# A change to a kernel

A Trainium2 kernel in raw Bass. Each change is traced through the code before it is run; then its result is given, and at the end why.

## The inputs

From the reference program:

~~~python
kernel_name = 'mk_sandwich_d1_jaxref_r4_cb061b'
_drawn_inputs = setup_inputs
def setup_inputs(seed: int=0):
    np.random.seed(seed)
    _w = jnp.asarray
    def _L0_attn_setup():
        import jax, jax.numpy as jnp
        import numpy as np
        import math
        DIM = 256
        HEADS = 16
        HEAD_DIM = DIM // HEADS
        B, N = (1, 1024)
        key = jax.random.key(seed)
        k1, k2, k3, k4 = jax.random.split(key, 4)
        content = jax.random.normal(k1, (B, N, DIM), dtype=jnp.float32)
        Wq = jnp.eye(DIM, dtype=jnp.float32) + 0.02 * jax.random.normal(k2, (DIM, DIM), dtype=jnp.float32)
        Wk = jnp.eye(DIM, dtype=jnp.float32) + 0.02 * jax.random.normal(k3, (DIM, DIM), dtype=jnp.float32)
        Wv = jnp.eye(DIM, dtype=jnp.float32) + 0.02 * jax.random.normal(k4, (DIM, DIM), dtype=jnp.float32)
        return {'content': content, 'Wq': Wq, 'Wk': Wk, 'Wv': Wv}
    _L0_attn_in = _L0_attn_setup()
    def _L0_ffn_setup():
        import jax, jax.numpy as jnp
        import numpy as np
        B, S, D = (4, 512, 256)
        E, K = (8, 2)
        DFF = 4 * D
        key = jax.random.key(seed)
        k1, k2, k3, k4 = jax.random.split(key, 4)
        x = jax.random.normal(k1, (B, S, D), dtype=jnp.float32)
        router_w = jax.random.normal(k2, (D, E), dtype=jnp.float32) * (1.0 / np.sqrt(D))
        w_fc = jax.random.normal(k3, (E, D, DFF), dtype=jnp.float32) * (1.0 / np.sqrt(D))
        w_proj = jax.random.normal(k4, (E, DFF, D), dtype=jnp.float32) * (1.0 / np.sqrt(DFF))
        return {'x': x, 'router_w': router_w, 'w_fc': w_fc, 'w_proj': w_proj}
    _L0_ffn_in = _L0_ffn_setup()
    _d = {'L0_attn_content': _L0_attn_in['content'], 'L0_attn_Wq': _L0_attn_in['Wq'], 'L0_attn_Wk': _L0_attn_in['Wk'], 'L0_attn_Wv': _L0_attn_in['Wv'], 'L0_ffn_router_w': _L0_ffn_in['router_w'], 'L0_ffn_w_fc': _L0_ffn_in['w_fc'], 'L0_ffn_w_proj': _L0_ffn_in['w_proj']}
    _x0 = _d['L0_attn_content']
    _d['L0_attn_content'] = jax.random.normal(jax.random.fold_in(jax.random.key(seed), 1), (4, 1024, 256), dtype=_x0.dtype)
    del _x0
    return _d
def setup_inputs(seed=0):
    import zlib
    import numpy as np
    out = dict(_drawn_inputs(seed))
    spreads = {}
    factors = {}
    for name, (base, spread) in spreads.items():
        noise = np.random.default_rng([zlib.crc32(name.encode()), seed]).standard_normal(out[name].shape)
        drawn = base * np.exp(spread * noise) if base else spread * noise
        out[name] = jnp.asarray(drawn.astype(out[name].dtype))
    for name, factor in factors.items():
        out[name] = (out[name] * factor).astype(out[name].dtype)
    return out
~~~

## The kernel

This version passes the check below. Parts that the changes do not touch are left out, as marked.

~~~python
import concourse.bass as bass
from concourse import mybir
from contextlib import ExitStack
def sandwich(nc, x_d, wq_d, wk_d, wv_d, router_d, wfc_d, wproj_d, out_d):
    F32, BF16, I32, U32 = mybir.dt.float32, mybir.dt.bfloat16, mybir.dt.int32, mybir.dt.uint32
    ACT = mybir.ActivationFunctionType
    ALU = mybir.AluOpType
    AX = mybir.AxisListType
    ds = bass.ds
    P = 128
    NB, N, D = x_d.shape
    H, DH = 16, D // 16
    KC = D // P
    QT = N // P
    NH = NB * H
    TT = NB * QT
    E, _, FF = wfc_d.shape
    FC = FF // P
    TOPK = 2
    NT = TT * TOPK + E - 1
    REG = NB * N + P
    CT = 512
    TPC = CT // P
# ... lines 24 to 27 left out
    EPS = 1e-5
    WSTEP = KC * FF
    assert WSTEP == FC * D and CPB == 2 and N == 1024
    qk_d = nc.dram_tensor("qk_parts", [2, 3, NB * D, N], BF16, kind="Internal").ap()
    xs_d = nc.dram_tensor("expert_in", [E * REG, D], F32, kind="Internal").ap()
# ... lines 33 to 36 left out
    with ctx:
        def sb(name, shape, dt=F32):
            return ctx.enter_context(nc.sbuf_tensor(name, shape, dt))
        def sem(name):
            return ctx.enter_context(nc.semaphore(name))
        wfc = sb("wfc", [P, E * WSTEP])
        arena = sb("arena", [P, E * WSTEP])
        yx = sb("yx", [P, TT, D])
        x1 = sb("x1", [P, TT, D])
        KB = 256
        GH = 4
        NSL = 3
        VW = DH + 1
        GQK = GH * 2 * KB
        v_sb = arena[:, 0:NH * QT * DH]
        a0 = NH * QT * DH
        slots = [arena[:, a0:a0 + 2 * GQK], arena[:, a0 + 2 * GQK:a0 + 4 * GQK], wfc[:, 6 * WSTEP:8 * WSTEP]]
# ... lines 54 to 60 stand in the diff
        w0 += NET * GH * 512
        md_sb = [wfc[:, w0 + s * GH * P:w0 + (s + 1) * GH * P].rearrange("p (h q) -> p h q", h=GH) for s in range(NET)]
# ... lines 63 to 69 stand in the diff
            pa, pb = yx_f, x1_f
        else:
            pa = sb("pa", [P, 32 * KB])[:, :]
            pb = sb("pb", [P, 16 * KB])[:, :]
# ... lines 74 to 81 left out
        resid = [pb[:, o + s * CT:o + (s + 1) * CT] for s in range(2)]
        ident = sb("ident", [P, P])
        stats = sb("stats", [P, 2, TPC, 6])
# ... lines 85 to 90 stand in the diff
        den_u = sb("den_u", [P, NSL, GH, QT // 2])
        den_t = sb("den_t", [P, QT // 2, 4])
        mparts = sb("mparts", [P, 2, 3, QT], BF16)
        mres = sb("mres", [P, 2, QT])
        zero8 = sb("zero8", [P, QT])
        mT = sb("mT", [P, P], BF16)
        dmask = sb("dmask", [P, QT])
        identb = sb("identb", [P, P], BF16)
        warm = sb("warm", [P, 2])
        pause = sb("pause", [P, 1])
        causal = sb("causal", [P, P])
# ... lines 102 to 108 stand in the diff
        topi = rt[:, 2 * TE:2 * TE + TPC * 8].bitcast(U32).rearrange("p (t e) -> p t e", e=8)
        slot_e = rt[:, 3 * TE:4 * TE].rearrange("p (t e) -> p t e", e=E)
        slot_j = rt[:, 4 * TE:6 * TE].rearrange("p (j t e) -> p j t e", j=TOPK, e=E)
        choice = rt[:, 6 * TE:6 * TE + TPC * TOPK].rearrange("p (t j) -> p t j", j=TOPK)
        zero = rt[:, 256:256 + D]
        oh = rt[:, 512:512 + TOPK * TT * E].rearrange("p (j t e) -> p j t e", j=TOPK, e=E)
        oh_bf = sb("oh_bf", [P, TT, E], BF16)
# ... lines 116 to 118 left out
        lower = sb("lower", [P, P], BF16)
        ones = sb("ones", [P, P], BF16)
# ... lines 121 to 128 left out
        pos_in = sb("pos_in", [P, TOPK, TT], I32)
# ... lines 130 to 139 left out
        x2T = sb("x2T", [P, KC, CT])
# ... lines 141 to 158 left out
        ps = ctx.enter_context(nc.psum_tensor("ps", [P, 8, 512], F32))
        def bk(i):
            return ps[:, i, :]
        s_w = sem("s_w")
        s_ident = sem("s_ident")
        s_const = sem("s_const")
# ... lines 165 to 182 left out
        s_S = sem("s_S")
        s_max = sem("s_max")
        s_dt = sem("s_dt")
        s_sp = sem("s_sp")
# ... lines 187 to 189 left out
        s_vc = sem("s_vc")
        s_ST = sem("s_ST")
        s_expB = sem("s_expB")
        s_mask = sem("s_mask")
        s_pv = sem("s_pv")
        s_poz = sem("s_poz")
        s_poc = sem("s_poc")
        s_T4 = sem("s_T4")
        s_rc = sem("s_rc")
        s_norm = sem("s_norm")
        s_zero = sem("s_zero")
        s_xsz = sem("s_xsz")
        s_pad = sem("s_pad")
        s_xin = sem("s_xin")
# ... lines 204 to 213 stand in the diff
        s_x2t = sem("s_x2t")
        s_x2e = sem("s_x2e")
        s_lg = sem("s_lg")
# ... lines 217 to 219 left out
        s_oh = sem("s_oh")
        s_rank = sem("s_rank")
        s_rt = sem("s_rt")
        s_rp = sem("s_rp")
        s_pos = sem("s_pos")
        s_pos2 = sem("s_pos2")
        s_tab = sem("s_tab")
        s_sc = sem("s_sc")
# ... lines 228 to 245 left out
        s_warm = sem("s_warm")
        block = ctx.enter_context(nc.Block())
        U = GH * QT
        NGR = NH // GH
# ... lines 250 to 252 left out
        HQ = QT // 2
        HALVES = (1, 0)
        BURSTS = tuple((i, 1) for i in range(QT)) + tuple((i, 0) for i in range(HQ))
        NBU = len(BURSTS)
        NCH = (NBU + HQ) * GH
        LAG_M, LAG_E, LAG_B = 9, 10, 9
        NPC = 1
        def diagonal(b):
            i, hf = BURSTS[b]
            return hf == i // 4
        def upper(b):
            i, hf = BURSTS[b]
# ... lines 265 to 276 left out
        ends = [max(b for b in range(NBU) if BURSTS[b][1] == hf) for hf in HALVES]
        at_poc = [at_piece[NPC * b + NPC - 1] + 1 for b in ends]
        at_turn = [x + 2 for x in at_poc]
        at_norm = [x + 2 for x in at_turn]
# ... lines 281 to 292 left out
        def due(at, k):
            return [(n, x // U) for n, x in enumerate(at) if x % U == k]
# ... lines 295 to 297 left out
        def live(p, back):
            return not isinstance(p, int) or 0 <= p - back < NGR
# ... lines 300 to 302 left out
        M_BEFORE_PV = (GH + 1, 2 * GH)
        M_AFTER_NORM = (2, 2, 2, 3)
        for hl, x in enumerate(at_m):
# ... lines 306 to 311 stand in the diff
            if isinstance(v, int) and v <= 0:
                return
            eng.wait_ge(s, v)
        def groups(eng, body):
            for p in range(NSL):
                body(p, p)
            with eng.Fori(0, (NGR - 1 - NSL) // NSL) as r:
                for u in range(NSL):
                    body(NSL * r + (NSL + u), u)
            for p in range(NGR - 1, NGR + 2):
                body(p, p % NSL)
# ... lines 323 to 333 left out
        def _(sp):
# ... lines 335 to 373 left out
            sp.dma_start(x1[:, :, :], x_t).then_inc(s_xin, 16)
            wfc_v = wfc_d.rearrange("e (k p) f -> p (e k) f", p=P)
            wfc_s = wfc[:, :].rearrange("p (c f) -> p c f", f=FF)
            def load_wfc(c):
                sp.dma_start(wfc_s[:, c:c + 1, :], wfc_v[:, c:c + 1, :]).then_inc(s_wfc, 16)
            with sp.Fori(0, (NGR - 1 - NSL) // NSL) as r:
                for u in range(NSL):
                    sp.wait_ge(s_ST, NCH * (NSL * r + (u + 1)))
# ... lines 382 to 393 stand in the diff
                at = sp.value_load(pad[0:1, ds(e, 1)], min_val=0, max_val=E * REG - P)
                sp.dma_start(xs_d[ds(at, P), :], zero).then_inc(s_xsz, 16)
            def fetch(t, s):
                at = sp.value_load(row[0:1, ds(t, 1)], min_val=0, max_val=E * REG - P)
                sp.dma_start(xslot[s], xs_d[ds(at, P), :]).then_inc(s_xs[s], 16)
            sp.wait_ge(s_tab, 1)
            sp.wait_ge(s_xsz, 16 * E)
            sp.wait_ge(s_sc, 16 * TT * TOPK)
# ... lines 402 to 426 left out
        def _(pool):
# ... lines 428 to 433 left out
            pool.memset(dmask[:, :], 0.0).then_inc(s_const, 1)
            pool.memset(zero8[:, :], 0.0).then_inc(s_const, 1)
            for u in range(NSL):
                pool.memset(vh[u], 1.0).then_inc(s_const, 1)
            pool.wait_ge(s_const, 8 + NSL)
            for u in range(NSL):
                pool.memset(ks[u][MROW:MROW + MR], 1.0).then_inc(s_const, 1)
            pool.wait_ge(s_const, 8 + 2 * NSL)
# ... lines 442 to 447 stand in the diff
                      allow_small_or_imprecise_dtypes=True).then_inc(s_const, 1)
            pool.iota(thr[:, :], [[P, TT]], base=0, channel_multiplier=0,
                      allow_small_or_imprecise_dtypes=True).then_inc(s_const, 1)
            pool.iota(iota_t[:, :], [[1, NT]], base=0, channel_multiplier=0,
                      allow_small_or_imprecise_dtypes=True).then_inc(s_const, 1)
            pool.wait_ge(s_const, NCONST - 6)
# ... lines 454 to 469 left out
            def split(b, cc):
                for g in range(4):
                    n = 4 * (CPB * b + cc) + g
                    pool.wait_ge(s_p2, n + 1)
                    pool.tensor_tensor(parts[g][:, 2, :], resid[g % 2], parts[g][:, 1, :],
                                       ALU.subtract).then_inc(s_p3, 1)
            with pool.Fori(0, NB) as b:
# ... lines 477 to 482 stand in the diff
                        if not live(p, back):
                            continue
                        h, s = GH * (p - back) + hl, hl % 2
                        nm, parts_ = negmax[:, s, :], mparts[:, s]
                        pool.wait_ge(s_max, QT * h + QT)
                        wait_pos(pool, s_mtp, h - 1)
                        pool.tensor_tensor(parts_[:, 0, :], nm, zero8[:, :], ALU.add).then_inc(s_sp, 1)
# ... lines 490 to 513 left out
                    for b, back in due(at_mask, k):
                        if not live(p, back) or not diagonal(b):
                            continue
                        g = p - back
                        pool.wait_ge(s_expB, NCH * g + (chunk_of(b, GH - 1) + 1))
                        wait_pos(pool, s_pv, NBU * g + b - NET + 1)
                        q = upper(b) - P
# ... lines 521 to 548 stand in the diff
            for t in range(TT):
                if t >= NG:
                    pool.wait_ge(s_o, t - NG + 1)
                    pool.wait_ge(s_out[t % NG], 16 * (t // NG))
                for j in range(TOPK):
                    pool.indirect_dma_start(out=ct[t % NG][:, j, :], out_offset=None, in_=ys_d,
                                            in_offset=bass.IndirectOffsetOnAxis(ap=pos[:, j, t:t + 1], axis=0))\
                        .then_inc(s_g[t % NG], 16)
        @block.scalar
        def _(act):
# ... lines 559 to 567 left out
            def project(b, cc, nxt):
# ... lines 569 to 577 left out
                for j in range(2):
                    act.wait_ge(s_v, 2 * c + j + 1)
                    for t in range(2):
                        i = TPC * cc + 2 * j + t
                        dst = v_sb.rearrange("p (b h i d) -> p b h i d", b=NB, h=H, i=QT)[:, ds(b, 1), :, i, :]
                        ins = nc.scalar.copy(dst, bk(6 + j)[:, t * D:(t + 1) * D]
                                             .rearrange("p (b h d) -> p b h d", b=1, h=H))
                    ins.then_inc(s_ve, 1)
            root_c(0, 0)
            copy_xn(0, 0)
# ... lines 588 to 595 stand in the diff
                        h = GH * (p - back) + hl
                        act.wait_ge(s_mtp, h + 1)
                        wait_pos(act, s_ex, h)
                        nc.scalar.copy(mT[MROW:MROW + MR, :],
                                       bk(6 + HALVES[M_HALF[hl]])[MROW:MROW + MR, 0:P]).then_inc(s_mtc, 1)
                    for c, back in due(at_chunk, k):
                        if not live(p, back):
                            continue
                        g = p - back
                        act.wait_ge(s_ST, NCH * g + c + 1)
                        if is_corner(c):
                            hl, i = divmod(c // 4, HQ)
                            if c < 4:
                                wait_pos(act, s_dt, g - 2)
                            nc.scalar.activation(bk(ebank(c)), bk(ebank(c)), ACT.Exp,
                                                 accum_out=den_u[:, (u - back) % NSL, hl, i:i + 1]).then_inc(s_expB, 1)
                            continue
                        b, hl = divmod(3 * (c // 4) + c % 4, GH)
# ... lines 614 to 644 stand in the diff
            def mix(t):
                for hf in range(2):
                    act.wait_ge(s_fc, 2 * t + hf + 1)
                    wait_pos(act, s_ht, 2 * t)
                    nc.scalar.activation(hid[:, hf * 512:(hf + 1) * 512], bk(1 + hf), ACT.Gelu).then_inc(s_ge, 1)
                act.wait_ge(s_ht, 2 * t + 1)
                wait_pos(act, s_pr, t)
                nc.scalar.copy(hidT[:, 0:4, :], bk(3).rearrange("p (c t) -> p c t", c=4)).then_inc(s_hea, 1)
# ... lines 653 to 665 stand in the diff
            pe.wait_ge(s_w, 64)
            def turn(n, s):
                pe.wait_ge(s_xn, n + 1)
                for kc in range(KC):
                    wait_pos(pe, (s_xta, s_xtd)[kc], n)
# ... lines 671 to 699 left out
            def chunk(p, u, c, back):
# ... lines 701 to 710 left out
                i, hf = BURSTS[b]
# ... lines 712 to 716 left out
            def pieces(p, u, k):
                for n, back in due(at_piece, k):
# ... lines 719 to 732 left out
                    for n, (kind, q0, q1) in enumerate(segments(b, piece)):
                        if kind == "d":
                            pe.wait_ge(s_mask, NDG * g + sum(diagonal(x) for x in range(b + 1)))
                        for hl in range(GH):
                            rows, lhs, rhs = {
                                "v": (VW, vh[v][:, hl, i, :], et[:, hl, q0:q1]),
                                "n": (VW, vone[:, :], et[:, hl, q0:q1]),
                                "d": (DH, vh[v][:, hl, i, 0:DH], md_sb[b % NET][:, hl, :])}[kind]
                            ins = nc.tensor.matmul(out[32 * hl:32 * hl + rows, q0:q1], lhs, rhs,
# ... lines 742 to 749 stand in the diff
                        hf = HALVES[j]
                        pe.wait_ge(s_poc, 2 * (p - back) + (j + 1))
                        for t in range(HQ):
                            ins = nc.tensor.transpose(bk(6 + hf)[:, t * P:(t + 1) * P],
                                                      po_sb[:, (HQ * hf + t) * P:(HQ * hf + t + 1) * P], ident[:, :])
                        ins.then_inc(s_T4, 1)
# ... lines 756 to 768 left out
                    for hl, back in due(at_m, k):
# ... lines 770 to 774 left out
                        wait_pos(pe, s_norm, 2 * past + (M_HALF[hl] + 1) if not isinstance(p, int) or past >= 0 else 0)
# ... lines 776 to 778 left out
                    for c, back in todo[1:]:
                        chunk(p, u, c, back)
            pe.wait_ge(s_poz, 1)
# ... lines 782 to 820 stand in the diff
            def transpose_x(t, s):
                pe.wait_ge(s_xs[s], 16 * (t // 2 + 1) if isinstance(t, int) else t * 8 + 8 * (2 - s))
                wait_pos(pe, s_me, t)
                for kc in range(KC):
                    ins = nc.tensor.transpose(bk(0)[:, kc * P:(kc + 1) * P], xslot[s][:, kc * P:(kc + 1) * P],
# ... lines 826 to 877 left out
        def _(dve):
            def ln_stats(src, s, n, s_chain, chain0, s_out_):
                for t in range(n):
                    nc.vector.bn_stats(stats[:, s, t, :], src[t]).then_inc(s_chain, 1)
                dve.wait_ge(s_chain, chain0 + n)
                nc.vector.memset(pause[:, :], 0.0)
                for t in range(n):
                    nc.vector.bn_aggr(mv[:, s, t, :], stats[:, s, t, :]).then_inc(s_chain, 1)
                dve.wait_ge(s_chain, chain0 + 2 * n)
                nc.vector.tensor_scalar(mv[:, s, 0:n, 1], mv[:, s, 0:n, 1], EPS, None, ALU.add).then_inc(s_out_, 1)
            def ln_apply(dst, src, s, n, s_chain, chain1):
                nc.vector.reciprocal(rstd[:, s, 0:n], std[:, s, 0:n]).then_inc(s_chain, 1)
                dve.wait_ge(s_chain, chain1)
                for t in range(n):
                    ins = nc.vector.tensor_scalar(dst[t], src[t], mv[:, s, t, 0:1], rstd[:, s, t:t + 1],
# ... lines 893 to 898 stand in the diff
            def apply_c(n, s):
                rows = [xc[s][:, t, :] for t in range(TPC)]
                dve.wait_ge(s_std, n + 1)
                ln_apply(rows, rows, s, TPC, s_bn, CH * (n + 1)).then_inc(s_xn, 1)
            def copy_xn(n, s):
                dve.wait_ge(s_xt, KC * (n + 1))
# ... lines 905 to 923 left out
            stats_c(0, 0, 16)
            apply_c(0, 0)
            copy_xn(0, 0)
# ... lines 927 to 985 stand in the diff
                dve.wait_ge(s_lg, g + 1)
                nc.vector.tensor_copy(lg, bk(2)[:, ds(g * TE, TE)].rearrange("p (t e) -> p t e", e=E)).then_inc(s_rt, 1)
                dve.wait_ge(s_rt, n + 1)
                nc.vector.memset(pause[:, :], 0.0)
                for t in range(TPC):
                    ins = nc.vector.max(top[:, t, :], lg[:, t, :])
                ins.then_inc(s_rt, 1)
                dve.wait_ge(s_rt, n + 2)
                nc.vector.memset(pause[:, :], 0.0)
                for t in range(TPC):
                    ins = nc.vector.max_index(topi[:, t, :], top[:, t, :], lg[:, t, :])
                ins.then_inc(s_rt, 1)
                nc.vector.tensor_tensor(gtmp[:, tiles], top[:, :, 1], top[:, :, 0], ALU.subtract).then_inc(s_d2, 1)
                dve.wait_ge(s_rt, n + 3)
                nc.vector.tensor_copy(choice, topi[:, :, 0:TOPK]).then_inc(s_rt, 1)
                dve.wait_ge(s_rt, n + 4)
                for j in range(TOPK):
                    ins = nc.vector.tensor_tensor(oh[:, j, tiles, :],
                                                  choice[:, :, j].unsqueeze(2).to_broadcast([P, TPC, E]),
                                                  iota_e[:, :].unsqueeze(1).to_broadcast([P, TPC, E]), ALU.is_equal)
                ins.then_inc(s_rt, 1)
                dve.wait_ge(s_rt, n + 5)
                nc.vector.tensor_tensor(oh_bf[:, tiles, :], oh[:, 0, tiles, :], oh[:, 1, tiles, :],
                                        ALU.add).then_inc(s_oh, 1)
            def place(g):
                tiles, n = ds(g * TPC, TPC), CRP * g
                dve.wait_ge(s_rank, g + 1)
                nc.vector.tensor_tensor(slot_e, rank[:, tiles, :], region[:, :].unsqueeze(1).to_broadcast([P, TPC, E]),
                                        ALU.add).then_inc(s_rp, 1)
                dve.wait_ge(s_rp, n + 1)
                for j in range(TOPK):
                    ins = nc.vector.tensor_tensor(slot_j[:, j], oh[:, j, tiles, :], slot_e, ALU.mult)
                ins.then_inc(s_rp, 1)
                dve.wait_ge(s_rp, n + 2)
                for j in range(TOPK):
                    ins = nc.vector.tensor_reduce(posf[:, j, tiles], slot_j[:, j], AX.X, ALU.add)
# ... lines 1022 to 1051 stand in the diff
                ins.then_inc(s_r, 1)
                dve.wait_ge(s_r, n_r[0])
            dve.wait_ge(s_rank, G)
            link(nc.vector.tensor_copy(cnt[:, :], rank[:, TT, :]))
# ... lines 1056 to 1184 left out
~~~

## The check

Each version is built for the chip and then run in the instruction-level simulator with its race detector on. The run must end, and the outputs must be finite and agree with the reference within bounds. A version can fail by a data race, a semaphore race, a deadlock, NaN or inf, wrong values, a read of memory that it has not written, or a refusal by the build. The simulator fills memory that was never written with NaN and refuses most reads of bytes that still belong to an earlier tile. The race detector takes semaphore waits and drains, with what follows from them, as order. Queue order serves between TensorE's matmuls and transposes, except in the row-tile case below; on another engine it does not order a compute instruction's write after an earlier compute instruction's read, whatever the distance. It also counts as data races, when nothing orders them, two engines on one PSUM bank and 32-partition quadrant, reads included; two matmuls from different row tiles of one tiling mode into one bank and quadrant; and two Pool instructions in which different Q7 cores both read or both write the same 16 partitions, the cores being counted from each operand's start partition. A wait on an engine's compute instruction covers its earlier compute instructions. Most reads of SBUF or PSUM bytes last written under another tensor's name are refused, padding included.

## Change 1, to the kernel above

~~~diff
--- before.py
+++ after.py
@@ -54,7 +54,7 @@
         assert a0 + 4 * GQK <= E * WSTEP and 2 * GQK == 2 * WSTEP
         qs = [sl[:, 0:GQK].bitcast(BF16).rearrange("p (h n) -> p h n", h=GH) for sl in slots]
         ks = [sl[:, GQK:2 * GQK].bitcast(BF16).rearrange("p (h n) -> p h n", h=GH) for sl in slots]
-        NET = 4
+        NET = 3
         w0 = 0
         et_sb = [wfc[:, w0 + s * GH * 512:w0 + (s + 1) * GH * 512].rearrange("p (h q) -> p h q", h=GH)
                  for s in range(NET)]
@@ -63,7 +63,9 @@
         w0 += NET * GH * P
         vh = [wfc[:, w0 + s * GH * QT * VW:w0 + (s + 1) * GH * QT * VW].rearrange("p (h i d) -> p h i d", h=GH, d=VW)
               for s in range(NSL)]
-        assert w0 + NSL * GH * QT * VW <= 6 * WSTEP
+        w0 += NSL * GH * QT * VW
+        po_sb = wfc[:, w0:w0 + N]
+        assert 4 * WSTEP <= w0 and w0 + N <= 6 * WSTEP
         yx_f = yx[:, :, :].rearrange("p t d -> p (t d)")
         x1_f = x1[:, :, :].rearrange("p t d -> p (t d)")
         if NB == 4:
@@ -85,6 +87,7 @@
         mv = sb("mv", [P, 2, TPC, 2])
         std = sb("std", [P, 2, TPC])
         rstd = sb("rstd", [P, 2, TPC])
+        mhalf = sb("mhalf", [P, TPC])
         negmax = sb("negmax", [P, 2, QT])
         vone = sb("vone", [P, VW])
         rden = sb("rden", [P, QT, 4])
@@ -102,7 +105,6 @@
         cst0 = sb("cst0", [P, 1])
         router = sb("router", [P, KC, E])
         rt = sb("rt", [P, N])
-        po_sb = rt[:, 0:N]
         TE = TPC * E
         lg = rt[:, 0:TE].rearrange("p (t e) -> p t e", e=E)
         top = rt[:, TE:TE + TPC * 8].rearrange("p (t e) -> p t e", e=8)
@@ -204,10 +206,10 @@
         s_wp = sem("s_wp")
         s_bny = sem("s_bny")
         s_vary = sem("s_vary")
-        s_stdy = sem("s_stdy")
+        s_rsy = sem("s_rsy")
         s_bnx = sem("s_bnx")
         s_varx = sem("s_varx")
-        s_stdx = sem("s_stdx")
+        s_rsx = sem("s_rsx")
         s_y2 = sem("s_y2")
         s_add = sem("s_add")
         s_x2 = sem("s_x2")
@@ -306,6 +308,24 @@
             j = M_HALF[hl]
             assert 0 < (x - at_norm[j]) % U < (pv0[j] - at_norm[j]) % U
             assert M_AFTER_NORM[hl] == (at_norm[j] + (x - at_norm[j]) % U) // U, (hl, (at_norm[j] + (x - at_norm[j]) % U) // U)
+        G = TT // TPC
+        LN_STEP, TAIL_END = 8, 49
+        at_stats = [LN_STEP * g + 1 for g in range(G)]
+        at_rs = [x + 2 for x in at_stats]
+        at_apply = [x + 4 for x in at_stats]
+        at_add = [x + 6 for x in at_stats]
+        at_turn_x = [x + LN_STEP + 6 for x in at_stats]
+        at_copy_x = [x + 1 for x in at_turn_x]
+        at_logits = [x + 2 for x in at_turn_x]
+        at_count = [x + 2 * LN_STEP + 6 for x in at_stats]
+        at_scatter = [3 * LN_STEP + 6 + n for n in range(G * TPC * TOPK)]
+        def in_tail(at):
+            return sum(x < TAIL_END for x in at)
+        def tail(at, p, k):
+            if not isinstance(p, int) or p < NGR:
+                return []
+            return [n for n, x in enumerate(at[:in_tail(at)]) if x == U * (p - NGR) + k]
+        assert in_tail(at_stats) == in_tail(at_apply) and in_tail(at_stats) * TPC <= TT - QT
         CRT, CRP = 5, 3
         NCONST = 26
         def wait_pos(eng, s, v):
@@ -382,12 +402,28 @@
                     load_group(NSL * r + (NSL + u), u)
             sp.wait_ge(s_ST, NCH * (NGR - NSL))
             load_group(NGR - 1, (NGR - 1) % NSL)
-            sp.wait_ge(s_pv, NBU * NGR)
-            for c in range(E * KC):
-                load_wfc(c)
-            for e in range(E):
+            def load_wproj(e):
                 sp.dma_start(arena[:, e * WSTEP:(e + 1) * WSTEP].rearrange("p (c d) -> p c d", c=FC),
                              wproj_d[e].rearrange("(c p) d -> p c d", p=P)).then_inc(s_wp, 16)
+            assert (NGR - 3) % NSL == 1 and (NGR - 2) % NSL == 2 and (NGR - 1) % NSL == 0 and a0 == 4 * WSTEP
+            sp.wait_ge(s_ST, NCH * (NGR - 2))
+            for e in (6, 7):
+                load_wproj(e)
+            sp.wait_ge(s_vc, NGR)
+            for e in range(4):
+                load_wproj(e)
+            sp.wait_ge(s_ST, NCH * (NGR - 1))
+            for c in range(6 * KC, 8 * KC):
+                load_wfc(c)
+            sp.wait_ge(s_ST, NCH * NGR)
+            for e in (4, 5):
+                load_wproj(e)
+            sp.wait_ge(s_pv, NBU * NGR)
+            for c in range(4 * KC):
+                load_wfc(c)
+            sp.wait_ge(s_T4, 2 * NGR)
+            for c in range(4 * KC, 6 * KC):
+                load_wfc(c)
             sp.wait_ge(s_pad, 1)
             sp.wait_ge(s_zero, 2)
             with sp.Fori(0, E) as e:
@@ -442,6 +478,8 @@
             pool.memset(vone[:, 0:DH], 0.0).then_inc(s_const, 1)
             pool.memset(vone[:, DH:VW], 1.0).then_inc(s_const, 1)
             pool.memset(cst0[:, :], 0.0).then_inc(s_zero, 1)
+            pool.memset(zero, 0.0).then_inc(s_zero, 1)
+            pool.memset(mhalf[:, :], -0.5).then_inc(s_zero, 1)
             pool.iota(iota_e[:, :], [[1, E]], base=0, channel_multiplier=0,
                       allow_small_or_imprecise_dtypes=True).then_inc(s_const, 1)
             pool.iota(region[:, :], [[REG, E]], base=0, channel_multiplier=0,
@@ -477,6 +515,29 @@
                 for cc in range(CPB):
                     split(b, cc)
             pool.wait_ge(s_const, NCONST)
+            def add_x1(g):
+                if g == 0:
+                    pool.wait_ge(s_xin, 16)
+                pool.wait_ge(s_y2, g + 1)
+                pool.tensor_tensor(x1[:, g * TPC:(g + 1) * TPC, :], x1[:, g * TPC:(g + 1) * TPC, :],
+                                   yx[:, g * TPC:(g + 1) * TPC, :], ALU.add).then_inc(s_add, 1)
+            def roots(g):
+                if g == 0:
+                    pool.wait_ge(s_zero, 3)
+                if g < G:
+                    pool.wait_ge(s_vary, g + 1)
+                    pool.tensor_tensor(rstd[:, 0, :], mv[:, 0, :, 1], mhalf[:, :], ALU.pow).then_inc(s_rsy, 1)
+                if g > 0:
+                    pool.wait_ge(s_varx, g)
+                    pool.tensor_tensor(rstd[:, 1, :], mv[:, 1, :, 1], mhalf[:, :], ALU.pow).then_inc(s_rsx, 1)
+            def scatter(n):
+                t, j = divmod(n, TOPK)
+                if n % (TPC * TOPK) == 0:
+                    pool.wait_ge(s_x2, t // TPC + 1)
+                    pool.wait_ge(s_pos, t // TPC + 1)
+                pool.indirect_dma_start(out=xs_d, in_=yx[:, t, :], in_offset=None,
+                                        out_offset=bass.IndirectOffsetOnAxis(ap=pos_in[:, j, t:t + 1], axis=0))\
+                    .then_inc(s_sc, 16)
             def body(p, u):
                 for k in range(U):
                     for hl, back in due(at_parts, k):
@@ -521,28 +582,24 @@
                         pool.tensor_tensor(md_sb[b % NET], et_sb[b % NET][:, :, q:q + P], causal[:, :].unsqueeze(1).to_broadcast([P, GH, P]),
                                            ALU.mult).then_inc(s_mask, 1)
                         pool.wait_ge(s_mask, NDG * g + sum(diagonal(x) for x in range(b + 1)))
+                    for g in tail(at_rs, p, k):
+                        roots(g)
+                    for g in tail(at_add, p, k):
+                        add_x1(g)
+                    for n in tail(at_scatter, p, k):
+                        scatter(n)
             groups(pool, body)
-            pool.wait_ge(s_xin, 16)
-            pool.wait_ge(s_norm, 2 * NGR)
-            pool.memset(zero, 0.0).then_inc(s_zero, 1)
-            def add_x1(g):
-                pool.wait_ge(s_y2, g + 1)
-                pool.tensor_tensor(x1[:, g * TPC:(g + 1) * TPC, :], x1[:, g * TPC:(g + 1) * TPC, :],
-                                   yx[:, g * TPC:(g + 1) * TPC, :], ALU.add).then_inc(s_add, 1)
-            def scatter(g):
-                pool.wait_ge(s_x2, g + 1)
-                pool.wait_ge(s_pos, g + 1)
-                for t in range(g * TPC, (g + 1) * TPC):
-                    for j in range(TOPK):
-                        pool.indirect_dma_start(out=xs_d, in_=yx[:, t, :], in_offset=None,
-                                                out_offset=bass.IndirectOffsetOnAxis(ap=pos_in[:, j, t:t + 1], axis=0))\
-                            .then_inc(s_sc, 16)
-            G = TT // TPC
-            for g in range(G + 3):
+            n0, per = in_tail(at_scatter), TPC * TOPK
+            for g in range(in_tail(at_add), G + 1):
+                for n in range(n0, (g - 3) * per):
+                    scatter(n)
+                n0 = (g - 3) * per
+                if g >= in_tail(at_rs):
+                    roots(g)
                 if g < G:
                     add_x1(g)
-                if g >= 3:
-                    scatter(g - 3)
+            for n in range(n0, G * per):
+                scatter(n)
             pool.wait_ge(s_pos2, 1)
             for s in range(2):
                 pool.wait_ge(s_ys[s], 16 * ((NT + 1 - s) // 2))
@@ -588,8 +645,14 @@
             chunk_steps(act, project)
             act.wait_ge(s_warm, 1)
             nc.scalar.activation(warm[:, 1:2], cst0[:, 0:1], ACT.Exp).then_inc(s_warm, 1)
+            def copy_x2(g):
+                for kc in range(KC):
+                    act.wait_ge(s_x2t, KC * g + kc + 1)
+                    nc.scalar.copy(x2T[:, kc, :], bk(kc)).then_inc(s_x2e, 1)
             def body(p, u):
                 for k in range(U):
+                    for g in tail(at_copy_x, p, k):
+                        copy_x2(g)
                     for hl, back in due(at_m, k):
                         if not live(p, back):
                             continue
@@ -614,31 +677,9 @@
                         wait_pos(act, s_pv, NBU * g + b - NET + 1)
                         nc.scalar.activation(et_sb[b % NET][:, hl, :], bk(ebank(c)), ACT.Exp).then_inc(s_expB, 1)
             groups(act, body)
+            for g in range(in_tail(at_copy_x), G):
+                copy_x2(g)
             act.wait_ge(s_warm, 2)
-            nc.scalar.activation(warm[:, 0:1], cst0[:, 0:1], ACT.Sqrt).then_inc(s_warm, 1)
-            def root_y(g):
-                act.wait_ge(s_vary, g + 1)
-                nc.scalar.activation(std[:, 0, :], mv[:, 0, :, 1], ACT.Sqrt).then_inc(s_stdy, 1)
-            def root_x(g):
-                act.wait_ge(s_varx, g + 1)
-                nc.scalar.activation(std[:, 1, :], mv[:, 1, :, 1], ACT.Sqrt).then_inc(s_stdx, 1)
-            def copy_x2(g):
-                for kc in range(KC):
-                    act.wait_ge(s_x2t, KC * g + kc + 1)
-                    nc.scalar.copy(x2T[:, kc, :], bk(kc)).then_inc(s_x2e, 1)
-            G = TT // TPC
-            root_y(0)
-            root_y(1)
-            root_x(0)
-            if G > 2:
-                with act.Fori(2, G) as g:
-                    root_y(g)
-                    root_x(g - 1)
-                    copy_x2(g - 2)
-            root_x(G - 1)
-            copy_x2(G - 2)
-            copy_x2(G - 1)
-            act.wait_ge(s_warm, 3)
             act.wait_ge(s_d2, TT // TPC)
             nc.scalar.activation(gtmp[:, :], gtmp[:, :], ACT.Exp).then_inc(s_ex2, 1)
             nc.scalar.activation(warm[:, 1:2], cst0[:, 0:1], ACT.Gelu).then_inc(s_warm, 1)
@@ -653,13 +694,13 @@
             mix(0)
             with act.Fori(1, NT) as t:
                 mix(t)
-            act.wait_ge(s_warm, 4)
+            act.wait_ge(s_warm, 3)
             nc.scalar.activation(warm[:, 0:1], cst0[:, 0:1], ACT.Sqrt).then_inc(s_warm, 1)
             with act.Fori(0, TT // 2) as q:
                 for s in range(2):
                     act.wait_ge(s_var3, 2 * q + s + 1)
                     nc.scalar.activation(std[:, s, 0:1], mv[:, s, 0, 1:2], ACT.Sqrt).then_inc(s_std3, 1)
-            act.wait_ge(s_warm, 5)
+            act.wait_ge(s_warm, 4)
         @block.tensor
         def _(pe):
             pe.wait_ge(s_ident, 1)
@@ -742,8 +783,43 @@
                                                    start=(i == 0 and piece == 0 and n == 0), stop=False, skip_group_check=True)
                     if piece == NPC - 1:
                         ins.then_inc(s_pv, 1)
+            def turn_x(g):
+                if g == 0:
+                    pe.wait_ge(s_max, QT * NH)
+                pe.wait_ge(s_x2, g + 1)
+                for kc in range(KC):
+                    wait_pos(pe, s_x2e, KC * g + kc - 1)
+                    for t in range(TPC):
+                        ins = nc.tensor.transpose(bk(kc)[:, t * P:(t + 1) * P],
+                                                  yx[:, g * TPC + t, kc * P:(kc + 1) * P], ident[:, :])
+                    ins.then_inc(s_x2t, 1)
+            def logits(g):
+                pe.wait_ge(s_x2e, KC * (g + 1))
+                for t in range(TPC):
+                    for kc in range(KC):
+                        ins = nc.tensor.matmul(bk(2)[:, (g * TPC + t) * E:(g * TPC + t + 1) * E],
+                                               x2T[:, kc, t * P:(t + 1) * P], router[:, kc, :],
+                                               start=(kc == 0), stop=(kc == KC - 1))
+                ins.then_inc(s_lg, 1)
+            rank = bk(3)[:, 0:(TT + 1) * E].rearrange("p (t e) -> p t e", e=E)
+            def count(g):
+                pe.wait_ge(s_oh, g + 1)
+                wait_pos(pe, s_rp, CRP * (g - 1) + 1 if g else 0)
+                nc.tensor.matmul(rank[:, g * TPC:(g + 1) * TPC, :], lower[:, :], oh_bf[:, g * TPC:(g + 1) * TPC, :],
+                                 start=(g == 0), stop=False, skip_group_check=True)
+                for t in range(g * TPC, (g + 1) * TPC):
+                    ins = nc.tensor.matmul(rank[:, t + 1:TT + 1, :], ones[:, :],
+                                           oh_bf[:, t, :].unsqueeze(1).to_broadcast([P, TT - t, E]),
+                                           start=False, stop=(t == TT - 1), skip_group_check=True)
+                ins.then_inc(s_rank, 1)
             def body(p, u):
                 for k in range(U):
+                    for g in tail(at_count, p, k):
+                        count(g)
+                    for g in tail(at_turn_x, p, k):
+                        turn_x(g)
+                    for g in tail(at_logits, p, k):
+                        logits(g)
                     for j, back in due(at_turn, k):
                         if not live(p, back):
                             continue
@@ -782,39 +858,14 @@
             pe.wait_ge(s_const, NCONST)
             groups(pe, body)
             pe.wait_ge(s_expB, NCH * NGR)
-            pe.wait_ge(s_max, QT * NH)
             pe.wait_ge(s_norm, 2 * NGR)
-            def route(g):
-                pe.wait_ge(s_x2, g + 1)
-                for kc in range(KC):
-                    wait_pos(pe, s_x2e, KC * g + kc - 1)
-                    for t in range(TPC):
-                        ins = nc.tensor.transpose(bk(kc)[:, t * P:(t + 1) * P],
-                                                  yx[:, g * TPC + t, kc * P:(kc + 1) * P], ident[:, :])
-                    ins.then_inc(s_x2t, 1)
-                pe.wait_ge(s_x2e, KC * (g + 1))
-                for t in range(TPC):
-                    for kc in range(KC):
-                        ins = nc.tensor.matmul(bk(2)[:, (g * TPC + t) * E:(g * TPC + t + 1) * E],
-                                               x2T[:, kc, t * P:(t + 1) * P], router[:, kc, :],
-                                               start=(kc == 0), stop=(kc == KC - 1))
-                ins.then_inc(s_lg, 1)
-            rank = bk(3)[:, 0:(TT + 1) * E].rearrange("p (t e) -> p t e", e=E)
-            def count(g):
-                pe.wait_ge(s_oh, g + 1)
-                wait_pos(pe, s_rp, CRP * (g - 1) + 1 if g else 0)
-                nc.tensor.matmul(rank[:, g * TPC:(g + 1) * TPC, :], lower[:, :], oh_bf[:, g * TPC:(g + 1) * TPC, :],
-                                 start=(g == 0), stop=False, skip_group_check=True)
-                for t in range(g * TPC, (g + 1) * TPC):
-                    ins = nc.tensor.matmul(rank[:, t + 1:TT + 1, :], ones[:, :],
-                                           oh_bf[:, t, :].unsqueeze(1).to_broadcast([P, TT - t, E]),
-                                           start=False, stop=(t == TT - 1), skip_group_check=True)
-                ins.then_inc(s_rank, 1)
-            G = TT // TPC
-            route(0)
-            for g in range(1, G):
-                count(g - 1)
-                route(g)
+            for g in range(in_tail(at_count), in_tail(at_logits)):
+                count(g)
+            for g in range(in_tail(at_logits), G):
+                turn_x(g)
+                logits(g)
+                if g > in_tail(at_logits):
+                    count(g - 1)
             count(G - 1)
             pe.wait_ge(s_tab, 1)
             pe.wait_ge(s_wfc, 16 * E * KC)
@@ -893,6 +944,20 @@
                                                   ALU.subtract, ALU.mult)
                 return ins
             CH = 2 * TPC + 1
+            def ln_bn(src, s, s_chain):
+                for t in range(TPC):
+                    nc.vector.bn_stats(stats[:, s, t, :], src[t]).then_inc(s_chain, 1)
+            def ln_aggr(s, s_chain):
+                for t in range(TPC):
+                    nc.vector.bn_aggr(mv[:, s, t, :], stats[:, s, t, :]).then_inc(s_chain, 1)
+            def ln_var(s, s_chain, chain0):
+                dve.wait_ge(s_chain, chain0 + 2 * TPC)
+                return nc.vector.tensor_scalar(mv[:, s, :, 1], mv[:, s, :, 1], EPS, None, ALU.add)
+            def ln_scale(dst, src, s):
+                for t in range(TPC):
+                    ins = nc.vector.tensor_scalar(dst[t], src[t], mv[:, s, t, 0:1], rstd[:, s, t:t + 1],
+                                                  ALU.subtract, ALU.mult)
+                return ins
             def stats_c(n, s, have):
                 dve.wait_ge(s_x[s], have)
                 ln_stats([xc[s][:, t, :] for t in range(TPC)], s, TPC, s_bn, CH * n, s_var)
@@ -927,59 +992,8 @@
             chunk_steps(dve, project)
             dve.wait_ge(s_ve, 2 * NB * CPB)
             nc.vector.memset(ps[:, 6:8, :], 0.0).then_inc(s_poz, 1)
-            def body(p, u):
-                for k in range(U):
-                    if live(p, 0):
-                        hl, i = divmod(k, QT)
-                        dve.wait_ge(s_S, U * p + k + 1)
-                        if k % QT == 0:
-                            wait_pos(dve, s_sp, 4 * (GH * p + hl - 1))
-                        nc.vector.tensor_reduce(negmax[:, hl % 2, i:i + 1], ps[:, 2 * (k % 2):2 * (k % 2) + 2, :],
-                                                AX.XY, ALU.max, negate=True).then_inc(s_max, 1)
-                    for j, back in due(at_poc, k):
-                        if not live(p, back):
-                            continue
-                        g, hf = p - back, HALVES[j]
-                        dve.wait_ge(s_pv, NBU * g + (ends[j] + 1))
-                        wait_pos(dve, s_T4, 2 * (g - 1) + (j + 1))
-                        nc.vector.tensor_copy(po_sb[:, hf * 512:(hf + 1) * 512], bk(6 + hf)).then_inc(s_poc, 1)
-                    for j, back in due(at_norm, k):
-                        if not live(p, back):
-                            continue
-                        g, v, hf = p - back, (u - back) % NSL, HALVES[j]
-                        o4 = bk(6 + hf).rearrange("p (i h r) -> p i h r", i=HQ, h=GH)
-                        sl = slice(HQ * hf, HQ * hf + HQ)
-                        dve.wait_ge(s_T4, 2 * g + (j + 1))
-                        if hf == 0:
-                            dve.wait_ge(s_expB, NCH * (g + 1))
-                            nc.vector.tensor_tensor(den_t[:, :, :], o4[:, :, :, DH],
-                                                    den_u[:, v].rearrange("p h i -> p i h"), ALU.add).then_inc(s_dt, 1)
-                            dve.wait_ge(s_dt, g + 1)
-                        nc.vector.reciprocal(rden[:, sl, :], den_t[:, :, :] if hf == 0 else o4[:, :, :, DH])\
-                          .then_inc(s_rc, 1)
-                        dve.wait_ge(s_rc, 2 * g + (j + 1))
-                        hh, bb = (GH * g) % H, (GH * g) // H
-                        dst = yx[:, ds(bb * QT + HQ * hf, HQ), ds(hh * DH, GH * DH)]
-                        nc.vector.tensor_tensor(dst.rearrange("p i (h d) -> p i h d", h=GH), o4[:, :, :, 0:DH],
-                                                rden[:, sl, :].unsqueeze(3).to_broadcast([P, HQ, GH, DH]),
-                                                ALU.mult).then_inc(s_norm, 1)
-            groups(dve, body)
-            dve.wait_ge(s_norm, 2 * NGR)
-            dve.wait_ge(s_xin, 16)
-            G = TT // TPC
             def rows(buf, g):
-                return [buf[:, ds(g * TPC + t, 1), :] for t in range(TPC)]
-            def stats_y(g):
-                ln_stats(rows(yx, g), 0, TPC, s_bny, CH * g, s_vary)
-            def apply_y(g):
-                dve.wait_ge(s_stdy, g + 1)
-                ln_apply(rows(yx, g), rows(yx, g), 0, TPC, s_bny, CH * (g + 1)).then_inc(s_y2, 1)
-            def stats_x(g):
-                dve.wait_ge(s_add, g + 1)
-                ln_stats(rows(x1, g), 1, TPC, s_bnx, CH * g, s_varx)
-            def apply_x(g):
-                dve.wait_ge(s_stdx, g + 1)
-                ln_apply(rows(yx, g), rows(x1, g), 1, TPC, s_bnx, CH * (g + 1)).then_inc(s_x2, 1)
+                return [buf[:, g * TPC + t:g * TPC + t + 1, :] for t in range(TPC)]
             rank = bk(3)[:, 0:(TT + 1) * E].rearrange("p (t e) -> p t e", e=E)
             def choose(g):
                 tiles, n = ds(g * TPC, TPC), CRT * g
@@ -1022,30 +1036,88 @@
                 ins.then_inc(s_rp, 1)
                 dve.wait_ge(s_rp, n + 3)
                 nc.vector.tensor_copy(pos_in[:, :, tiles], posf[:, :, tiles]).then_inc(s_pos, 1)
-            def group(g, third, fourth):
-                stats_y(g)
-                stats_x(g - 1)
-                apply_y(g)
-                apply_x(g - 1)
-                if third:
+            def ln_first(g):
+                y, x = g < G, 0 < g <= G
+                if g == 0:
+                    dve.wait_ge(s_const, NCONST)
+                    dve.wait_ge(s_norm, 2 * (NGR - QT // 2))
+                if g == G - QT // TPC:
+                    dve.wait_ge(s_norm, 2 * NGR)
+                if y:
+                    ln_bn(rows(yx, g), 0, s_bny)
+                if x:
+                    dve.wait_ge(s_add, g)
+                    ln_bn(rows(x1, g - 1), 1, s_bnx)
+                if y:
+                    dve.wait_ge(s_bny, 2 * TPC * g + TPC)
+                if x:
+                    dve.wait_ge(s_bnx, 2 * TPC * (g - 1) + TPC)
+                nc.vector.memset(pause[:, :], 0.0)
+                if y:
+                    ln_aggr(0, s_bny)
+                if x:
+                    ln_aggr(1, s_bnx)
+                if y:
+                    ln_var(0, s_bny, 2 * TPC * g).then_inc(s_vary, 1)
+                if x:
+                    ln_var(1, s_bnx, 2 * TPC * (g - 1)).then_inc(s_varx, 1)
+            def ln_second(g):
+                y, x = g < G, 0 < g <= G
+                if 0 <= g - 2 < G:
                     choose(g - 2)
-                if fourth:
+                if 0 <= g - 3 < G:
                     place(g - 3)
-            dve.wait_ge(s_const, NCONST)
-            stats_y(0)
-            apply_y(0)
-            for g in range(1, min(G, 3)):
-                group(g, g >= 2, False)
-            if G > 3:
-                with dve.Fori(3, G) as g:
-                    group(g, True, True)
-            stats_x(G - 1)
-            apply_x(G - 1)
-            if G > 2:
-                place(G - 3)
-            choose(G - 2)
-            choose(G - 1)
-            place(G - 2)
+                if y:
+                    dve.wait_ge(s_rsy, g + 1)
+                    ln_scale(rows(yx, g), rows(yx, g), 0).then_inc(s_y2, 1)
+                if x:
+                    dve.wait_ge(s_rsx, g)
+                    ln_scale(rows(yx, g - 1), rows(x1, g - 1), 1).then_inc(s_x2, 1)
+            def body(p, u):
+                for k in range(U):
+                    for g in tail(at_stats, p, k):
+                        ln_first(g)
+                    for g in tail(at_apply, p, k):
+                        ln_second(g)
+                    if live(p, 0):
+                        hl, i = divmod(k, QT)
+                        dve.wait_ge(s_S, U * p + k + 1)
+                        if k % QT == 0:
+                            wait_pos(dve, s_sp, 4 * (GH * p + hl - 1))
+                        nc.vector.tensor_reduce(negmax[:, hl % 2, i:i + 1], ps[:, 2 * (k % 2):2 * (k % 2) + 2, :],
+                                                AX.XY, ALU.max, negate=True).then_inc(s_max, 1)
+                    for j, back in due(at_poc, k):
+                        if not live(p, back):
+                            continue
+                        g, hf = p - back, HALVES[j]
+                        dve.wait_ge(s_pv, NBU * g + (ends[j] + 1))
+                        wait_pos(dve, s_T4, 2 * (g - 1) + (j + 1))
+                        nc.vector.tensor_copy(po_sb[:, hf * 512:(hf + 1) * 512], bk(6 + hf)).then_inc(s_poc, 1)
+                    for j, back in due(at_norm, k):
+                        if not live(p, back):
+                            continue
+                        g, v, hf = p - back, (u - back) % NSL, HALVES[j]
+                        o4 = bk(6 + hf).rearrange("p (i h r) -> p i h r", i=HQ, h=GH)
+                        sl = slice(HQ * hf, HQ * hf + HQ)
+                        dve.wait_ge(s_T4, 2 * g + (j + 1))
+                        if hf == 0:
+                            dve.wait_ge(s_expB, NCH * (g + 1))
+                            nc.vector.tensor_tensor(den_t[:, :, :], o4[:, :, :, DH],
+                                                    den_u[:, v].rearrange("p h i -> p i h"), ALU.add).then_inc(s_dt, 1)
+                            dve.wait_ge(s_dt, g + 1)
+                        nc.vector.reciprocal(rden[:, sl, :], den_t[:, :, :] if hf == 0 else o4[:, :, :, DH])\
+                          .then_inc(s_rc, 1)
+                        dve.wait_ge(s_rc, 2 * g + (j + 1))
+                        hh, bb = (GH * g) % H, (GH * g) // H
+                        dst = yx[:, ds(bb * QT + HQ * hf, HQ), ds(hh * DH, GH * DH)]
+                        nc.vector.tensor_tensor(dst.rearrange("p i (h d) -> p i h d", h=GH), o4[:, :, :, 0:DH],
+                                                rden[:, sl, :].unsqueeze(3).to_broadcast([P, HQ, GH, DH]),
+                                                ALU.mult).then_inc(s_norm, 1)
+            groups(dve, body)
+            for g in range(in_tail(at_stats), G + 3):
+                if g <= G:
+                    ln_first(g)
+                ln_second(g)
             n_r = [0]
             def link(ins):
                 n_r[0] += 1
~~~

### Trace

1. The diff, hunk by hunk.
- `NET` 4→3: slots of `et_sb` and `md_sb`, and the waits with `b - NET + 1`.
- `po_sb` moves from `rt` to `wfc[:, w0:w0+N]`; new assert.
- `mhalf` is new, [P, 4]; `s_stdy`/`s_stdx` become `s_rsy`/`s_rsx`.
- New schedule lists `at_stats` … `at_scatter`, `TAIL_END = 49`, `in_tail`, `tail`.
- SP: wproj and wfc loads start earlier, behind `s_ST`, `s_vc`, `s_pv`, `s_T4`.
- Pool: `zero` and `mhalf` memsets move to the start (`s_zero`); `roots`, `add_x1`, `scatter` run in the tail and after it.
- ACT: square roots removed, `copy_x2` in the tail and after it, `s_warm` counts lowered by one.
- PE: `route` is split into `turn_x` and `logits`; both and `count` run in the tail and after it. Banks 0 to 3, `s_x2t`, `s_x2e`, `s_lg`, `s_rank`.
- DVE: `ln_first`/`ln_second` in the tail and after it; `mv`, `stats`, `rstd`, `yx`, `x1`.

2. Constants: NB=4, QT=8, TT=32, TPC=4, G=8, U=32, GH=4, NH=64, NGR=16, NBU=12, NCH=64, WSTEP=2048, E=8, KC=2.

3. Layout in `wfc`. `et_sb` takes 3·2048=6144, `md_sb` 3·512=1536 (to 7680), `vh` 3·544=1632 (to 9312), `po_sb` 9312 to 10336. The assert 8192 <= 9312 and 10336 <= 12288 holds. `po_sb` is written by `tensor_copy(po_sb[:, hf*512...])` before each transpose, under the name `wfc`. Closed.

4. NET=3. Slot `b % NET` across groups: 12 is a multiple of 3, so the rotation continues. The writer waits `s_pv >= 12g + b - 2`, which is burst b-3 finished, the last user of the slot. No overwrite. Could the shorter ring deadlock PE against ACT? `at_piece` and `at_chunk` stand in left-out lines, so this stays open.

5. SP loads. wproj e 6,7 land in arena 12288:16384 = slot 1, last group 13; the wait is 64·14, so group 13 is done. e 0..3 land in `v_sb`, after `s_vc >= 16`. wfc chunks 12..15 land in slot 2, last group 14; the wait is 64·15. e 4,5 land in slot 0, last group 15, after 64·16. Chunks 0..7 cover 0:8192 after every PV; chunks 8..11 cover `po_sb` after `s_T4 >= 32`. `assert ... a0 == 4 * WSTEP` holds (8192). Closed.

6. `s_zero`: three Pool increments in the order `cst0`, `zero`, `mhalf`. SP waits 2, which covers `zero`; `roots(0)` waits 3. `zero` is rt[256:512]; `slot_j` and `choice` end at 6·32+8=200 and `oh` begins at 512. No overlap now that `po_sb` has left `rt`. Closed.

7. Tail lists. Tail x = 32(p-16)+k, and `groups` runs p = 16 and 17 in full, so x = 0..63 is visited and only entries below 49 count.
- `at_stats` = 8g+1: 1, 9, 17, 25, 33, 41 → 6.
- `at_rs` 8g+3: 6. `at_apply` 8g+5: last 45 → 6. `at_add` 8g+7: last 47 → 6.
- `at_turn_x` = 8g+15: 15, 23, 31, 39, 47 → 5.
- `at_copy_x` = 8g+16: 16, 24, 32, 40, 48 → 5.
- `at_logits` = 8g+17: 17, 25, 33, 41, 49 → 4, since 49 is not below 49.
- `at_count` = 8g+23: 23, 31, 39, 47 → 4.
- `at_scatter` = 30+n: 19.
The assert compares only stats with apply (6=6) and 24 <= 24. It passes and says nothing of `at_turn_x` against `at_logits`.

8. DVE. The tail covers g 0..5, the rest starts at `in_tail(at_stats)` = 6. `ln_first(0)` waits `s_norm >= 24`, the first three batches, rows 0..23; `ln_first(6)` waits 32 before batch 3. Each g runs once. Reads of `x1` wait `s_add`, behind `s_xin` in Pool's `add_x1(0)`. Closed.

9. Pool. `roots` runs 0..5, then 6, 7, 8; `add_x1` 0..5, then 6, 7. Scatters are 0..18, then 19..23, 24..31, 32..39, then 40..63. Once each. `scatter(0)` at x=30 needs `place(0)`, DVE x=29; that needs `count(0)`, PE x=23, which needs `choose(0)`, DVE x=21. No cycle. Closed.

10. ACT. `copy_x2` 0..4 in the tail, then `range(5, 8)`. Once each; the waits on `s_x2t` run from 1 to 16.

11. PE. Is each `turn_x` issued once? In the tail: `turn_x` 0..4, `logits` 0..3, `count` 0..3. After it, `for g in range(in_tail(at_count), in_tail(at_logits))` is range(4, 4), empty. Then `for g in range(in_tail(at_logits), G): turn_x(g)` begins at 4. So `turn_x(4)` is issued twice: at x=47 (p=17, k=15) and again after the body. The post-loop assumes the turn and logits counts agree, and they are 5 and 4.

12. Consequences. The first `turn_x(4)` raises `s_x2t` to 9 and 10. ACT `copy_x2(4)`, at x=48, waits 9 and reads bk(0), then waits 10 and reads bk(1), raising `s_x2e` to 9 and 10. The second `turn_x(4)` waits `s_x2e >= KC*4+kc-1`, that is 7 and 8, which `copy_x2(3)` already met. It writes bk(0) and bk(1) again with no wait on `copy_x2(4)`.

13. Does something between supply the order? PE waits `s_expB >= 1024` and `s_norm >= 32` after the body. `s_norm` is a DVE increment, and the printed norm path waits on `s_T4` and `s_expB`, not `s_x2e`. `s_expB` comes from ACT and would cover `copy_x2(4)` only if the last exp were issued after x=48. `at_chunk` is in left-out lines, but the exps precede the PV, the transposes and the norm of the same group, so the last exp should lie well before the end of the tail.

14. An independent check that does not rest on `at_chunk`: the second `turn_x(4)` raises `s_x2t` to 11 and 12. ACT `copy_x2(5)` waits 11, so it may write `x2T[:, 0, :]` at once. PE `logits(4)`, issued after the second turn, reads `x2T` behind only `s_x2e >= 10`. Normally `turn_x(5)`, issued after `logits(4)`, gates that copy. Now nothing orders the overwrite after the read: write against read in SBUF. Then `turn_x(5)` waits `s_x2e >= 9` and 10, already met, and writes bk(0) while `copy_x2(5)` reads it. The Trainium skill's PSUM page says two engines on one bank and quadrant at once collide, reads included.

15. Values would also be wrong: `copy_x2(5)` takes group 4's tokens or a mixture, and later groups are one behind. No hang comes of it: the extra increments only release waits earlier.

16. Other places. `ALU.pow` on Pool with SBUF operands all starting at partition 0: the Trainium skill does not say whether this op is refused. `turn_x(0)` waits `s_max >= 512`, so banks 0..3 are free of score reads. The `s_warm` counts drop by one with the removed Sqrt. Nothing earlier was found.

17. Weighing. The doubled `turn_x(4)` is certain on every schedule and leaves ACT and PE unordered on `x2T` and on banks 0 and 1. The race is met before wrong outputs can be compared. The forecast is a data race; wrong values would be next, and the open NET=3 schedule and the Pool `pow` are lesser risks.

Verdict before the run: it fails with a data race (chance of passing: 4 in 100).

### Result

The version failed with a data race.

~~~text
PsumBankConflict: PSUM bank conflict (core 0): Activation READ(ps) and the earlier PE WRITE(ps) both use PSUM bank 0, partitions 0-31, and nothing orders them: the earlier instruction is PE instruction #4192 and engine Activation is only synchronized with PE instructions through #4184.
Prior Instruction I-8170 :  PE Matmult out=[dt.float32@ps_set+384:[[4096, 128], [1, 128]]] in=[dt.float32@ident_set:[[128, 128], [1, 128]], dt.float32@yx_set+4864:[[8192, 128], [1, 128]]] start_tensor_calc=True stop_tensor_calc=True is_transpose=True tile_size=(128, 128) tile_position=(0, 0)  update:S[s_x2t]++1
Current Instruction I-4299 : ACT TensorCopy wait:S[s_x2t]>=9 out=[dt.float32@x2T_set:[[1024, 128], [1, 512]]] in=[dt.float32@ps_set:[[4096, 128], [1, 512]]]  update:S[s_x2e]++1
Prior Instruction Traceback:
  File
~~~

## Trying a fix

Steps 11 and 12 found this. The message's `S[s_x2t]>=9` is the wait of `copy_x2(4)`. PE #4192 reads `yx_set+4864`, which is tile 19, `kc` 0, `t` 3, in the second `turn_x(4)`. A repair must issue that turn only once, while `logits(4)` stays after the loop.

~~~diff
--- before.py
+++ after.py
@@ -863,5 +863,6 @@
                 count(g)
             for g in range(in_tail(at_logits), G):
-                turn_x(g)
+                if g >= in_tail(at_turn_x):
+                    turn_x(g)
                 logits(g)
                 if g > in_tail(at_logits):
~~~

PE now issues turns 0 to 4 in the tail and 5 to 7 after it; logits and counts also run once each. `s_x2t` ends at 16, and `copy_x2(5)` waits for a turn issued after `logits(4)`. `choose(4)` gets its logits before `turn_x(5)` needs `s_x2` at 6, so no cycle appears. The message shows PE already past the attention body, which makes a `NET` deadlock unlikely. What remains is a fault in the later, partly unprinted expert phase. Chance of passing: 87 in 100.

The patched version failed with a data race.

~~~text
RaceCondition: Single-core race (core 0)
READ(rt) without proper synchronization with prior op WRITE(rt) which is DVE instruction #1214, but this READ is only synchronized with DVE instructions through #1212.
Prior Instruction I-11031 : DVE TensorTensor wait:S[s_rank]>=8 out=[dt.float32@rt_set+96:[[1024, 128], [1, 32]]] in=[dt.float32@ps_set+1760:[[4096, 128], [1, 32]], dt.float32@region_set:[[8, 128], [0, 4], [1, 8]]] op=AluOpType.add  update:S[s_rp]++1
Current Instruction I-11033 : DVE TensorTensor wait:S[s_rp]>=22 out=[dt.float32@rt_set+128:[[1024, 128], [1, 32]]] in=[dt.float32@rt_set+736:[[1024, 128], [1, 32]], dt.float32@rt_set+96:[[1024, 128], [1, 32]]] op=AluOpType.mult 
~~~

### A second try, on top of the first

The first fault is gone and a second one that it hid shows. `rt_set+736` is `oh` for tile 28 (512+28*8), so both instructions are in `place(7)`: `slot_e` is written, then multiplied behind `S[s_rp]>=22`. Seven earlier places leave 21, so a single `place(7)` would need its own `slot_e` increment for 22. Here the wait stops at #1212, before #1214, as in a second `place(7)`, where the first had already raised `s_rp` to 24. Before the change the printed calls ended with `place(G - 2)`; the last placement likely stands in the left-out lines after `link`. The new loop to `G + 3` adds `ln_second(10)`, whose only work is `place(7)`. A repair must end the loop one step earlier, since the remaining call cannot be edited.

~~~diff
--- before.py
+++ after.py
@@ -1116,5 +1116,5 @@
                                                 ALU.mult).then_inc(s_norm, 1)
             groups(dve, body)
-            for g in range(in_tail(at_stats), G + 3):
+            for g in range(in_tail(at_stats), G + 2):
                 if g <= G:
                     ln_first(g)
~~~

The loop now ends with `ln_second(9)`, which still does `choose(7)` and `place(6)`, the last ones the old printed code did. The remaining `place(7)` then raises `s_rp` from 21 to 24 and `s_pos` from 7 to 8, which the last scatters await. The risks are that the left-out call is only inferred, so `s_pos` could stop at 7 and deadlock, and that the expert phase hides another fault. The match with the old sequence outweighs them. Chance of passing: 84 in 100.

The patched version passed the check.

The run confirms one turn per group, and that `ln_second(10)` was surplus; the patched version was not run on a chip. It is consistent with the guess at a left-out `place(7)`, which stays unprinted. Both patches cure their faults and add no waits. The overlap stays, and nothing of the change is given up. The first forecast's "What remains is a fault in the later, partly unprinted expert phase" was wrong: the next one lay in routing, in `place(7)`.

## Why change 1 failed

For the turns the message's rule decides: two engines on one PSUM bank and the same partitions need an order between them, and the Trainium skill's PSUM page calls the overlap a collision, reads included. A turn waits for `s_x2e` at `KC * g + kc - 1`, which counts the previous group's copy out of bank `kc`. That is enough while each group is turned once, as in the old `route(g)`, which held transposes and logits together. The tail issues five turns but four logits, and the loop starts both at 4, so the second `turn_x(4)` asks for a count that `copy_x2(3)` had met and does not wait for `copy_x2(4)`.

The placement falls under another rule: for the race detector, a Vector read of bytes that an earlier Vector instruction wrote needs a drain, or a wait that covers that write. The Trainium skill's VectorE page gives stale reads on trn2 without one. A wait whose count was reached before the write does not order the read after it. The printed calls once stopped at `place(G - 2)`, which left the count for the last placement exact.

A chip would be harmed by the doubled turn too: it raises `s_x2t` to 11 and 12, which releases `copy_x2(5)` onto group 4's tokens, and accesses may collide (not run). For the doubled placement the printed lines show no such harm: it computes the same positions again from the same inputs.

The trace in hindsight. The trace's forecast was right. Steps 11 and 12 decided it. Step 4 left the `NET` = 3 schedule open and step 16 the Pool `pow`; the patched version keeps both, which settles them for the simulator. Step 13 rested on the left-out `at_chunk`; the message confirms that nothing ordered the pair. Step 14's race on `x2T` comes from the same repeat, which the patched version lacks. Step 8 traced only the layer norm calls and not the `place` calls of `ln_second`, so the second fault was missed. The signs were printed: the old calls stopped at `place(G - 2)`, while Pool waits for `s_pos` 8, so a later call likely stands in left-out lines. The first message did not report it; the second run did.

To carry over. When a loop is split into an unrolled tail and a remainder, count for each operation how many trips the tail already issued, and start the remainder of each operation at its own count, not at a neighbour's. Count the end as well: a trip that later code still makes must be made in one of the two places only.
